# A change to a kernel

A Trainium2 kernel in raw Bass. Each change is traced through the code before it is run; then its result is given, and at the end why.

## The inputs

From the reference program:

~~~python
kernel_name = 'mk_macaron_d2_jaxref_r8_4f1001'
~~~

The reference program's inputs, by name, type and shape:

~~~text
L0_attn_hidden_states: float32 [4, 1024, 256]
L0_attn_Wq: float32 [2048, 256]
L0_attn_bq: float32 [2048]
L0_attn_Wk: float32 [512, 256]
L0_attn_bk: float32 [512]
L0_attn_Wv: float32 [512, 256]
L0_attn_bv: float32 [512]
L0_attn_Wo: float32 [256, 2048]
L0_ffn_weight: float32 [256, 256]
L0_ffn_bias: float32 [256]
L1_attn_w_qkv: float32 [256, 6144]
L1_attn_w_out: float32 [2048, 256]
L1_ffn_Wr: float32 [256, 1]
L1_ffn_br: float32 [1]
L1_ffn_W1: float32 [256, 1024]
L1_ffn_b1: float32 [1024]
L1_ffn_W2: float32 [1024, 256]
L1_ffn_b2: float32 [256]
~~~

## The kernel

This version passes the check below. Parts that the changes do not touch are left out, as marked.

~~~python
import concourse.bass as bass
from concourse import mybir
from contextlib import ExitStack
F32 = mybir.dt.float32
F32R = mybir.dt.float32r
BF16 = mybir.dt.bfloat16
ALU = mybir.AluOpType
ACT = mybir.ActivationFunctionType
AX = mybir.AxisListType
P = 128
B, S, D = 4, 1024, 256
KT = D // P
TB = S // P
NT = B * TB
H, HD = 16, 128
KVH = 4
GQ = H // KVH
CH = 512
NC = S // CH
TC = CH // P
# ... lines 21 to 28 left out
def split3(nc, out, ah, al, bh, bl, start, stop):
    nc.tensor.matmul(out, al, bh, start=start, stop=False)
    nc.tensor.matmul(out, ah, bh, start=False, stop=False)
    return nc.tensor.matmul(out, ah, bl, start=False, stop=stop)
FIRST, MID, LAST, TAIL, AHEAD = "first", "mid", "last", "tail", "ahead"
class Shared:
    def __init__(self, nc, ctx):
        def sb(name, shape, dt):
            return ctx.enter_context(nc.sbuf_tensor(name, shape, dt))
        self.x = sb("x_resident", [P, NT, D], F32)
        self.ident = sb("ident", [P, P], F32)
# ... lines 40 to 52 left out
    def sem(self, name):
        self.sems.append(self.nc.alloc_semaphore(name=name))
        return self.sems[-1]
# ... lines 56 to 59 left out
def aggregate(nc, dve, sh, s_mv, g, n=TB, lo=0):
    hi = lo + n
    mean_e, m2_e, mean_o, m2_o = (sh.stats[:, lo:hi, i] for i in (1, 2, 4, 5))
    nc.vector.tensor_tensor(sh.agg[:, 0, lo:hi], mean_e, mean_o, ALU.subtract).then_inc(s_mv, 1)
# ... lines 64 to 74 left out
class Ln:
    def __init__(self, sh, tag):
        self.stats, self.mv, self.eps, self.rstd = (sh.sem(f"{tag}_{n}") for n in ("stats", "mv", "eps", "rstd"))
def ln_rstd(nc, pool, sh, ln, g, n=TB, lo=0):
    at = slice(lo, lo + n)
# ... lines 80 to 83 left out
SC = float(HD) ** -0.5
# ... lines 85 to 87 left out
ROUTED_JOBS = {10: ("R", 0), 11: ("R", 1), 30: ("G", 0), 31: ("T", 0), 32: ("T", 1), 33: ("M1", 0), 34: ("M1", 1),
               35: ("M1", 2), 36: ("M1", 3), 37: ("HX", 0), 39: ("HX", 1), 41: ("M2", 0), 43: ("M2", 1), 45: ("M2", 2),
               47: ("M2", 3), 50: ("SC", 0), 51: ("SC", 1), 52: ("SC", 2), 53: ("SC", 3)}
QUANT_JOBS = {10: ("QT", 0), 12: ("QT", 1), 13: ("QP", 0), 14: ("QP", 1), 15: ("QP", 2), 16: ("QP", 3)}
TURN_JOBS = {5: ("X", 0), 6: ("X", 1), 7: ("X", 2), 8: ("X", 3)}
# ... lines 93 to 99 stand in the diff
class Plan:
    def __init__(self, begin, end, rows, chain, tail, banks, own):
        self.rows, self.banks = rows, banks
        self.at, self.first, self.last = {}, {}, {}
        t = begin
        for kind, b, earliest in chain:
            t = max(t, earliest)
            jobs, count = STEPS[kind]
            for s in range(count):
                while s in jobs and len(rows(t)) > 1:
# ... lines 110 to 113 left out
        for kind, b in tail:
# ... lines 115 to 117 left out
        self.begin, self.end = begin, t + 1
# ... lines 119 to 124 left out
        self.place, self.claim, self.high, self.by_dve, self.by_act, self.taker = {}, {}, {}, {}, {}, []
# ... lines 126 to 134 left out
        self.at[t] = kind, b, s
        self.first.setdefault((kind, b), t)
        self.last[kind, b] = t
# ... lines 138 to 140 left out
        kind, b, s = self.at[t]
# ... lines 142 to 148 left out
        self.claim[key] = len(self.taker)
        if kind in HIGHS:
# ... lines 151 to 154 left out
    def made(self, kind, v, part):
        return self.place[kind, v, part] + 1
class Chain:
# ... lines 158 to 176 left out
        self.before = sb("before", [P, P], F32)
# ... lines 178 to 189 left out
        self.zero, self.one = self.cols[:, 0:1], self.cols[:, 1:2]
# ... lines 191 to 203 left out
    def begin(self, sh, tag, plan, ps_job, tile):
        def sem(name):
            return sh.sem(f"{tag}_{name}")
        self.plan, self.ps_job, self.tile, self.own_emptied = plan, ps_job, tile, {}
        self.ln = Ln(sh, tag)
        self.made, self.high, self.taken, self.took = (sem(n) for n in ("made", "high", "taken", "took"))
        self.xs_set, self.w_hi, self.w_lo = sem("xs"), sem("w_hi"), sem("w_lo")
        self.q_xn, self.q_amax, self.q_sc, self.q_rec, self.q_qm, self.q_qb, self.q_bias, self.q_add = (
            sem(f"q_{n}") for n in ("xn", "amax", "scale", "rec", "qm", "qb", "bias", "add"))
        self.f_xn, self.f_dot, self.f_l, self.f_half, self.f_add, self.f_nm, self.f_e, self.f_cmp = (
            sem(f"f_{n}") for n in ("xn", "dot", "l", "half", "add", "nm", "e", "cmp"))
        self.f_part, self.f_rank, self.f_hot, self.f_sel, self.f_es, self.f_zs, self.f_zi, self.f_wt = (
            sem(f"f_{n}") for n in ("part", "rank", "hot", "sel", "es", "zs", "zi", "wt"))
        self.f_g, self.f_gh, self.f_gl, self.f_oh = (sem(f"f_{n}") for n in ("g", "gh", "gl", "oh"))
        self.f_ol = sem("f_ol")
# ... lines 219 to 229 left out
def wait_emptied(pe, c, n):
    if n >= c.plan.banks:
        by, count = c.plan.taker[n - c.plan.banks]
        pe.wait_ge({"act": c.took, "dve": c.taken, **c.own_emptied}[by], count)
def claim(pe, c, kind, v, part):
    wait_emptied(pe, c, c.plan.claim[kind, v, part])
# ... lines 236 to 246 left out
        kind, b, s = c.plan.at[t]
        for part, steps in ((W1, W1_STEPS), (W2, W2_STEPS)):
# ... lines 249 to 257 left out
def split_mlp(nc, pool, c, part, v, src):
    hi, lo = weight_unit(c, part, v)
    f, m = v // 8, v % 8 // 2
    if part == W1:
        pool.wait_ge(c.made, c.plan.made("G", f, 0) if m < 2 else c.plan.made("M1", f, m - 2))
    else:
        pool.wait_ge(c.made, c.plan.made("HX", f, 1) if m == 0 else c.plan.made("M2", f, m - 1))
    n = mlp_split(part, v)
    nc.gpsimd.tensor_tensor(hi, src, c.zero.to_broadcast([P, D]), ALU.add).then_inc(c.w_hi, 1)
    pool.wait_ge(c.w_hi, n)
    nc.gpsimd.tensor_tensor(lo, src, hi.bitcast(F32), ALU.subtract).then_inc(c.w_lo, 1)
# ... lines 269 to 280 left out
def pool_background(nc, pool, sh, c, t):
    if t not in c.plan.at:
        return
    kind, b, s = c.plan.at[t]
# ... lines 285 to 287 left out
    if kind in QUANT:
        if s == 6:
            pool.wait_ge(c.q_xn, TB * (n + 1))
            at = c.group(b, 0, TB)
            nc.gpsimd.tensor_tensor(at, at, sh.bias_half[:].unsqueeze(1).to_broadcast([P, TB, D]), ALU.add).then_inc(c.q_bias, 1)
        if 14 <= s < 18:
            j = s - 14
            pool.wait_ge(c.q_bias, n + 1)
            pool.wait_ge(c.taken, c.plan.by_dve["QP", n, j])
            at = c.group(b, 2 * j, 2 * j + 2)
            nc.gpsimd.tensor_tensor(at, at, c.half, ALU.add).then_inc(c.q_add, 1)
    if kind in ROUTED and s in HALVES:
        i = HALVES.index(s)
        pool.wait_ge(c.f_half, 4 * n + i + 1)
        at = c.group(b, 2 * i, 2 * i + 2)
        nc.gpsimd.tensor_tensor(at, c.half, at, ALU.add).then_inc(c.f_add, 1)
def act_evict(nc, act, c, t):
    if not c.plan.job(t - 1):
        return
    kind, v, part = c.plan.job(t - 1)
    if kind in ("QP", "M2", "SC"):
        return
    act.wait_ge(c.made, c.plan.made(kind, v, part))
    src = c.bank(kind, v, part)
    if kind == "QT":
        nc.scalar.activation(c.qT[:, 4 * part:4 * part + 4].rearrange("p t k d -> p (t k d)"), src[:].bitcast(BF16),
                             ACT.Copy).then_inc(c.took, 1)
    elif kind == "X":
        nc.scalar.activation(c.xh[:, v % 2, :, PAIR // 2 * part:PAIR // 2 * (part + 1)],
                             src[:].rearrange("p (k t) -> p k t", k=KT), ACT.Copy).then_inc(c.high, 1)
    elif kind == "R":
        nc.scalar.activation(c.row[:, part * CH:(part + 1) * CH], src[:], ACT.Copy).then_inc(c.took, 1)
    elif kind == "G":
        act.wait_ge(c.f_add, 4 * v + 4)
        nc.scalar.activation(c.fh, src[:, 0:D].rearrange("p (k t) -> p k t", k=KT), ACT.Copy).then_inc(c.high, 1)
    elif kind == "T":
        nc.scalar.activation(c.hotT[:, 4 * part:4 * part + 4, :].rearrange("p t d -> p (t d)"), src[:],
                             ACT.Copy).then_inc(c.took, 1)
    elif kind == "M1":
        nc.scalar.activation(c.hid[:, part * D:(part + 1) * D], src[:, 0:D], ACT.Copy).then_inc(c.took, 1)
# ... lines 328 to 340 left out
    kind, b, s = c.plan.at[t]
    n = c.plan.no[kind, b]
    if kind in QUANT:
# ... lines 344 to 353 left out
    if kind in ROUTED:
# ... lines 355 to 369 left out
    kind, v, part = c.plan.job(t - 1)
    b = c.plan.at[t - 1][1]
    if kind in ACT_TAKES:
        return
    src = c.bank(kind, v, part)
    if kind in ("X", "G"):
# ... lines 376 to 424 left out
def dve_compare(nc, dve, c, n, q):
    j, what = divmod(q, 3)
    own = c.logit[:, j:j + 1]
# ... lines 428 to 437 left out
def dve_background(nc, dve, sh, c, t):
    if t not in c.plan.at:
        return
    kind, b, s = c.plan.at[t]
# ... lines 442 to 452 left out
    if kind in QUANT:
# ... lines 454 to 466 left out
    if kind in ROUTED:
# ... lines 468 to 498 left out
        if s in (38, 40):
            i = (s - 38) // 2
            dve.wait_ge(c.f_gh, 2 * n + i + 1)
            nc.vector.tensor_tensor(c.gl[:, 4 * i:4 * i + 4, :], c.g, c.gh[:, 4 * i:4 * i + 4, :].bitcast(F32),
                                    ALU.subtract).then_inc(c.f_gl, 1)
        if s == 49:
            dve.wait_ge(c.f_oh, n + 1)
            nc.vector.tensor_tensor(c.ofl, c.o[:], c.ofh.bitcast(F32), ALU.subtract).then_inc(c.f_ol, 1)
def pe_background(nc, pe, sh, c, t):
    if not c.plan.job(t):
        return
    kind, v, part = c.plan.job(t)
# ... lines 511 to 541 left out
        last = nc.tensor.matmul(out[:, D:D + TB], c.one.to_broadcast([P, P]), c.ex[:], start=True, stop=True)
# ... lines 543 to 545 left out
    elif kind == "M1":
        pe.wait_ge(c.w_lo, mlp_split(W1, 8 * v + 2 * part + 1))
        if part == 0:
            pe.wait_ge(c.taken, c.plan.by_dve["G", v, 0])
# ... lines 550 to 570 left out
    last.then_inc(c.made, 1)
class KvWeights:
    def __init__(self, nc, sh, ctx):
        def sb(name, shape, dt):
            return ctx.enter_context(nc.sbuf_tensor(f"li_{name}", shape, dt))
        self.hi, self.lo = (sb(f"wkv_{part}", [P, KT, 2 * KVH * HD], F32R) for part in ("hi", "lo"))
        self.bias = sb("bkv", [P, 2 * KVH * HD], F32)
def first_layer_phase(nc, sh, c, kv, a):
    with ExitStack() as ctx:
        def sb(name, shape, dt):
            return ctx.enter_context(nc.sbuf_tensor(f"qa_{name}", shape, dt))
        def sem(name):
            return sh.sem(f"qa_{name}")
# ... lines 584 to 601 left out
        s_w, s_id, s_v, s_wt, s_const, s_small, s_kv, s_kvh, s_kvl = (
            sem(n) for n in ("w", "ident", "w_chain", "w_turned", "const", "small", "kv", "kv_hi", "kv_lo"))
        s_st, s_mv, s_eps, s_rstd, s_xn, s_amax, s_sc, s_rec, s_qm, s_qb, s_t, s_qT, s_acc, s_y, s_yb, s_x = (sem(n) for n in (
            "stats", "mv", "eps", "rstd", "xn", "amax", "scale", "rec", "qm", "qb", "t", "qT", "acc", "y", "ybias", "x"))
        sh.x_in = [sem(f"x_in{b}") for b in range(B)]
# ... lines 607 to 611 left out
        def _(sp):
# ... lines 613 to 618 left out
            sp.dma_start(kv.bias[:], a["lin_kv_b"].partition_broadcast(P)).then_inc(s_small, 16)
# ... lines 620 to 627 left out
        def _(pool):
            nc.gpsimd.memset(sh.ident[:], 0.0).then_inc(s_id, 1)
# ... lines 630 to 642 left out
            for i in range(TB // 2):
                x = sh.x[:, 2 * i:2 * i + 2, :]
                nc.gpsimd.tensor_tensor(x, x, sh.bias_half[:].unsqueeze(1).to_broadcast([P, 2, D]), ALU.add).then_inc(s_yb, 1)
# ... lines 646 to 651 left out
        def _(dve):
# ... lines 653 to 676 left out
            for h in range(2):
# ... lines 678 to 681 left out
                nc.vector.tensor_reduce(amax[:, at], xn[:, at, :], AX.X, ALU.max, apply_absolute_value=True).then_inc(s_amax, 1)
# ... lines 683 to 686 left out
            dve.wait_ge(s_kvh, 1)
            nc.vector.tensor_tensor(wl, w_raw, wh.bitcast(F32), ALU.subtract).then_inc(s_kvl, 1)
# ... lines 689 to 697 left out
        def _(act):
            act.wait_ge(s_kv, 16)
            nc.scalar.activation(wh, w_raw, ACT.Copy).then_inc(s_kvh, 1)
            for j in range(TB + 1):
                if j < TB:
                    if j % 4 == 0:
                        act.wait_ge(s_rec, j // 4 + 1)
                    nc.scalar.activation(qm[:, j, :], xn[:, j, :], ACT.Copy, scale=rec[:, j:j + 1], bias=MAGIC).then_inc(s_qm, 1)
                if j >= 1:
                    act.wait_ge(s_qm, j)
                    nc.scalar.activation(qb[:, j - 1, :], qm[:, j - 1, :], ACT.Copy, bias=-MAGIC).then_inc(s_qb, 1)
# ... lines 709 to 732 left out
                                            start=(k == 0), stop=(k == KT - 1))
                if j % 2:
                    last.then_inc(s_acc, 1)
LAG = 2
LOOP = 2 * H
# ... lines 738 to 762 stand in the diff
    m = t - LAG
    if 0 <= m < LOOP * B:
        for j in range(3):
# ... lines 766 to 775 stand in the diff
        for kind, v, part in rows.get(t, []):
            if kind == "KV":
                kv_time[t] = len(kv_time), v, part
    made_time = {}
    for t in range(BEGIN, END + LAG):
        for kind, v, part in rows.get(t, []):
            if kind == "MADE":
                made_time[t] = 2 * v + part
    with ExitStack() as ctx:
        def sb(name, shape, dt):
            return ctx.enter_context(nc.sbuf_tensor(f"li_{name}", shape, dt))
        def pair(name, shape):
            return sb(f"{name}_hi", shape, F32R), sb(f"{name}_lo", shape, F32R)
        def sem(name):
            return sh.sem(f"li_{name}")
        xh, xl = c.xh, c.xl
        xs = sb("xn", [P, 2, PAIR], F32)
        wh, wl, bkv = kv.hi, kv.lo, kv.bias
        z = sb("z", [P, 3, 2 * PK], F32)
# ... lines 795 to 801 stand in the diff
        wo_raw = sb("wo_raw", [P, CH], F32)
        woh, wol = pair("wo", [P, CH])
        wq_raw = sb("wq_raw", [P, 2, KT * HD], F32)
        wqh, wql = pair("wq", [P, 2, KT * HD])
        wq_kept = nc.dram_tensor("li_wq_kept", (H, 2, P, KT * HD), F32).ap()
        wo_kept = nc.dram_tensor("li_wo_kept", (2 * KVH, 2, P, CH), F32).ap()
        bias_in = sb("bias_in", [P, H], F32)
        bias = sb("bias", [P, 2, H], F32)
        norm = sb("norm", [P, TC], F32)
        rnorm = sb("rnorm", [P, TC], F32)
# ... lines 812 to 822 stand in the diff
        s_wq_kept, s_wq_back = ([sem(f"{n}{i}") for i in range(2)] for n in ("wq_kept", "wq_back"))
        s_wo_kept, s_wo_back = sem("wo_kept"), sem("wo_back")
        s_q, s_uq, s_eq, s_f, s_ph, s_pl, s_y, s_norm, s_rn, s_x, s_y3, s_x3 = (sem(n) for n in (
            "q", "uq", "eq", "f", "ph", "pl", "y", "norm", "rn", "x", "y3", "x3"))
        s_raw = [sem("raw0"), sem("raw1")]
        s_split = sem("split")
# ... lines 829 to 836 stand in the diff
        def q_step(t):
            return 0 <= t < END
        def y_step(t):
            return LAG <= t < END + LAG
        def x_tile_of(m, j):
            return sh.x[:, m // LOOP * TB + m % 2 * TC + j, :]
        def ready(dve, kind, b):
            if kind == "QA":
                dve.wait_ge(sh.x_in[b], 16)
            if kind == "QB":
# ... lines 847 to 855 stand in the diff
                if hh >= 2:
                    sp.wait_ge(s_wql, hh - 1)
                sp.dma_start(wq_raw[:, hh % 2, :], a["lin_q_w"][hh, :, :]).then_inc(s_wq[hh % 2], 16)
            def keep_wq(hh):
                sp.wait_ge(s_wql, hh + 1)
                sp.dma_start(wq_kept[hh, 0], wqh[:, hh % 2, :].bitcast(F32)).then_inc(s_wq_kept[hh % 2], 16)
                sp.dma_start(wq_kept[hh, 1], wql[:, hh % 2, :].bitcast(F32)).then_inc(s_wq_kept[hh % 2], 16)
            def fetch_wq(hh):
                if hh == H:
                    sp.wait_ge(s_wq_kept[0], 32 * (H // 2))
                    sp.wait_ge(s_wq_kept[1], 32 * (H // 2))
                sp.wait_ge(s_q, 2 * hh - 2)
                sp.dma_start(wqh[:, hh % 2, :].bitcast(F32), wq_kept[hh % H, 0]).then_inc(s_wq_back[hh % 2], 16)
                sp.dma_start(wql[:, hh % 2, :].bitcast(F32), wq_kept[hh % H, 1]).then_inc(s_wq_back[hh % 2], 16)
# ... lines 870 to 878 left out
            def fetch_wo(i):
                if i == 2 * KVH:
                    sp.wait_ge(s_wo_kept, 32 * 2 * KVH)
                sp.wait_ge(c.made, made("MADE", (i - 1) // 2, (i - 1) % 2))
                sp.dma_start(woh[:].bitcast(F32), wo_kept[i % (2 * KVH), 0]).then_inc(s_wo_back, 16)
                sp.dma_start(wol[:].bitcast(F32), wo_kept[i % (2 * KVH), 1]).then_inc(s_wo_back, 16)
# ... lines 885 to 910 left out
        def _(pool):
            n = 0
            def split_wq(hh):
# ... lines 914 to 921 left out
                nc.gpsimd.tensor_tensor(wql[:, par, :], wq_raw[:, par, :], wqh[:, par, :].bitcast(F32),
                                        ALU.subtract).then_inc(s_wql, 1)
            pool.wait_ge(s_bias_in, 16)
            nc.gpsimd.tensor_tensor(bias[:, 0, :], c.zero.to_broadcast([P, H]), bias_in[:], ALU.subtract).then_inc(s_bias, 1)
            nc.gpsimd.tensor_tensor(bias[:, 1, :], bias_in[:], c.one.to_broadcast([P, H]), ALU.add).then_inc(s_bias, 1)
            split_wq(0)
            for t in range(BEGIN, plan.end):
                if q_step(t - 1):
                    k = t - 1
                    pool.wait_ge(s_ph, k + 1)
                    nc.gpsimd.tensor_tensor(pl[:, k % (LAG + 1), :], f[:, k % 2, :], ph[:, k % (LAG + 1), :].bitcast(F32),
                                            ALU.subtract).then_inc(s_pl, 1)
                if y_step(t - 1):
                    m = t - 1 - LAG
                    pool.wait_ge(s_y3, m + 1)
                    x = x_tile_of(m, 3)
                    nc.gpsimd.tensor_tensor(x, ybuf[:, m % 2, :], x, ALU.add).then_inc(s_x3, 1)
# ... lines 939 to 945 stand in the diff
                if made_time.get(t + 1, 2 * KVH) < 2 * KVH:
                    i = made_time[t + 1]
                    pool.wait_ge(s_woh, i + 1)
                    nc.gpsimd.tensor_tensor(wol[:], wo_raw[:], woh[:].bitcast(F32), ALU.subtract).then_inc(s_wol, 1)
                for part, v in mlp_pieces(c, t):
                    pool.wait_ge(s_raw[n % 2], 16 * (n // 2) + 16)
                    split_mlp(nc, pool, c, part, v, raw[:, n % 2, :])
                    nc.gpsimd.sem_inc(s_split, 1)
                    n += 1
                if t + 3 in NORM_FIRST:
                    ln_rstd(nc, pool, sh, ln, NORM_FIRST.index(t + 3), TB, TB)
                pool_background(nc, pool, sh, c, t)
        @block.scalar
        def _(act):
            def evict(t):
                for kind, v, part in rows.get(t - 1, []):
                    if kind == "KV":
                        continue
                    act.wait_ge(c.made, made(kind, v, part))
                    src = c.bank(kind, v, part)
# ... lines 966 to 991 stand in the diff
                    if t >= 2:
                        act.wait_ge(s_pl, t - 1)
                    nc.scalar.activation(f[:, t % 2, :], c.own_bank(("QUERY", t)), ACT.Relu, scale=-1.0,
                                         bias=bias[:, 0, t // 2 % H:t // 2 % H + 1]).then_inc(s_uq, 1)
                    act.wait_ge(s_uq, t + 1)
                    nc.scalar.activation(f[:, t % 2, :], f[:, t % 2, :], ACT.Exp, scale=-1.0).then_inc(s_eq, 1)
                if y_step(t):
                    act.wait_ge(s_y, t - LAG + 1)
                    if t > LAG:
                        act.wait_ge(s_rn, t - LAG)
                    for own, banks in out_banks(t - LAG):
                        last = nc.scalar.activation(norm[:, own], ps[:, banks, D], ACT.Copy, bias=ATT_EPS)
                    last.then_inc(s_norm, 1)
                if t - 1 in kv_time:
                    k, v, i = kv_time[t - 1]
                    act.wait_ge(c.taken, by_dve["KV", v, i])
                    nc.scalar.activation(ekk[:, k % 2, :], z[:, k % 3, 0:PK], ACT.Relu, scale=-1.0).then_inc(s_ek, 1)
                    act.wait_ge(s_ek, 2 * k + 1)
                    nc.scalar.activation(ekk[:, k % 2, :], ekk[:, k % 2, :], ACT.Exp, scale=-1.0).then_inc(s_ek, 1)
# ... lines 1011 to 1019 stand in the diff
                    act.wait_ge(s_rn, m + 1)
                    if m >= 2:
                        act.wait_ge(s_x3, m - 1)
                    nc.scalar.activation(ybuf[:, m % 2, :], c.own_bank(("OUT", m, 3))[:, 0:D], ACT.Copy, scale=rnorm[:, 3:4]).then_inc(s_y3, 1)
                if made_time.get(t + 1, 2 * KVH) < 2 * KVH:
                    i = made_time[t + 1]
                    act.wait_ge(s_wo, 16 * i + 16)
                    if i:
                        act.wait_ge(s_wo_kept, 32 * i)
                        act.wait_ge(c.made, made("MADE", (i - 1) // 2, (i - 1) % 2))
                    nc.scalar.activation(woh[:], wo_raw[:], ACT.Copy).then_inc(s_woh, 1)
        @block.vector
        def _(dve):
            def evict(t):
                for kind, v, part in rows.get(t - 1, []):
                    src = c.bank(kind, v, part)
                    if kind == "KV":
                        k = kv_time[t - 1][0]
                        dve.wait_ge(c.made, made(kind, v, part))
                        if k >= 3:
                            dve.wait_ge(s_kl, k - 2)
                        at = v % 2 * 2 * PK
                        nc.vector.tensor_tensor(z[:, k % 3, :], src[:], bkv[:, at:at + 2 * PK], ALU.add).then_inc(c.taken, 1)
                        continue
                    dve.wait_ge(c.high, high[kind, v, part])
                    if kind == "N":
# ... lines 1046 to 1058 stand in the diff
                                                ALU.subtract).then_inc(c.taken, 1)
            def normalise(t):
                for b, first in enumerate(NORM_FIRST):
                    s = t - first + 5
                    if 0 <= s < 3:
                        if s == 0 and b >= 1:
                            dve.wait_ge(c.q_add, 4 * plan.no["QA", b] + 4)
# ... lines 1066 to 1070 left out
                if t + 1 in NORM_AT:
# ... lines 1072 to 1074 left out
                    if part >= 2:
                        dve.wait_ge(c.made, made("N", b, part - 2))
                    elif b:
                        dve.wait_ge(c.made, made("N", b - 1, part + 2))
                    for j in range(2):
                        layernorm_tile(nc, sh, xs[:, part % 2, j * D:(j + 1) * D], sh.x[:, b * TB + 2 * part + j, :],
                                       TB + 2 * part + j).then_inc(s_xs, 1)
# ... lines 1082 to 1087 stand in the diff
                    zk = z[:, k % 3, 0:PK]
                    nc.vector.scalar_tensor_tensor(zk, zk, 1.0, ekk[:, k % 2, :], ALU.add, ALU.max).then_inc(s_phik, 1)
                normalise(t)
                dve_background(nc, dve, sh, c, t)
                if q_step(t):
                    dve.wait_ge(s_eq, t + 1)
                    nc.vector.scalar_tensor_tensor(f[:, t % 2, :], c.own_bank(("QUERY", t)), bias[:, 1, t // 2 % H:t // 2 % H + 1], f[:, t % 2, :],
                                                   ALU.add, ALU.max).then_inc(s_f, 1)
                if y_step(t):
                    m = t - LAG
# ... lines 1098 to 1103 left out
                    for j in range(3):
                        x = x_tile_of(m, j)
                        nc.vector.scalar_tensor_tensor(x, c.own_bank(("OUT", m, j))[:, 0:D], rnorm[:, j:j + 1], x, ALU.mult, ALU.add).then_inc(s_x, 1)
        @block.tensor
        def _(pe):
            def job(kind, v, part):
                out = claim(pe, c, kind, v, part)
                if kind == "N":
                    pe.wait_ge(s_xs, TB * v + 2 * part + 2)
                    for j in range(2):
                        for k in range(KT):
                            last = nc.tensor.transpose(out[:, k * 2 * P + j * P:k * 2 * P + (j + 1) * P],
                                                       xs[:, part % 2, j * D + k * P:j * D + (k + 1) * P], sh.ident[:])
                elif kind == "KV":
                    b, p = divmod(v, 2)
                    if p == 0 and part % 2 == 0:
                        pe.wait_ge(c.taken, by_dve["N", b, part // 2])
                    ts, ws = slice(part * P, (part + 1) * P), slice(p * 2 * PK, (p + 1) * 2 * PK)
# ... lines 1122 to 1138 stand in the diff
                    else:
# ... lines 1140 to 1146 stand in the diff
                        pe.wait_ge(s_wql, t // 2 + 1)
                    elif t % 2 == 0:
                        pe.wait_ge(s_wq_back[t // 2 % 2], 32 * (t // 2 // 2 - H // 2 + 1))
                    wait_emptied(pe, c, plan.claim["QUERY", t])
                    ts = slice((t % 2) * CH, (t % 2 + 1) * CH)
                    for k in range(KT):
                        ws = slice(k * HD, (k + 1) * HD)
                        last = split3(nc, c.own_bank(("QUERY", t)), wqh[:, t // 2 % 2, ws], wql[:, t // 2 % 2, ws],
                                      xh[:, t // LOOP % 2, k, ts], xl[:, t // LOOP % 2, k, ts], start=(k == 0), stop=(k == KT - 1))
                    last.then_inc(s_q, 1)
                if y_step(t):
                    m = t - LAG
                    head = m // 2 % H
                    pe.wait_ge(s_pl, m + 1)
                    if m % 4 == 0:
                        pe.wait_ge(c.taken, by_dve["MADE", m // LOOP * KVH + head // GQ, head // 2 % 2])
                    for j in range(TC):
                        wait_emptied(pe, c, plan.claim["OUT", m, j])
                        ts = slice(j * P, (j + 1) * P)
# ... lines 1166 to 1171 stand in the diff
UNITS = B * H
RING = 4
SLOTS = TB * UNITS
XS = 3
def head_jobs(u):
    own, nxt, last = 0 <= u < UNITS, u + 1 < UNITS, u >= 1
    if u < 0:
        return [(0, "K", 0, 0, False), (1, "K", 0, 1, False), (4, "V", 0, 0, False), (5, "Q", 0, 0, False),
                (6, "V", 0, 1, False), (7, "Q", 0, 1, False)]
    rows = []
    if nxt:
        rows += [(0, "K", u + 1, 0, False), (1, "K", u + 1, 1, False)]
    if u % 2 == 0 and own and u:
        rows += [(1, "V", u // 2, 1, True)]
    if last:
        rows += [(2, "Y", u - 1, 0, False), (3, "Y", u - 1, 1, False)]
# ... lines 1188 to 1202 left out
def attention_rows(heads, t):
    rows = []
# ... lines 1205 to 1218 left out
def attention_phase(nc, sh, c, a, out):
    WK, WQ, WV, WO = range(4)
    heads = {u: head_jobs(u) for u in range(-1, UNITS + 1)}
    plan = Plan(0, SLOTS + TB, lambda t: attention_rows(heads, t),
                [("QB", 1, 4), ("FA", 1, 0), ("X", 1, 0), ("QB", 2, 0), ("FA", 2, 0), ("X", 2, 0), ("FB", 0, TB * H + TB),
                 ("QB", 3, 0), ("FA", 3, 0), ("X", 3, 0), ("FB", 1, 2 * TB * H + TB), ("FB", 2, 3 * TB * H + TB)], [], 3, turns_at)
    made, high, by_dve, by_act = plan.made, plan.high, plan.by_dve, plan.by_act
    w_in = a["attn_w"]
    with ExitStack() as ctx:
        def sb(name, shape, dt):
            return ctx.enter_context(nc.sbuf_tensor(f"at_{name}", shape, dt))
        def pair(name, shape):
            return sb(f"{name}_hi", shape, F32R), sb(f"{name}_lo", shape, F32R)
        def sem(name):
            return sh.sem(f"at_{name}")
# ... lines 1234 to 1248 left out
        ps_job = [ctx.enter_context(nc.psum_tensor(f"at_ps_job{i}", [P, CH], F32)) for i in range(3)]
        s_spill, s_back = sem("spill"), sem("back")
        s_raw = [sem(f"raw{i}") for i in range(RING)]
        s_wh, s_split = [sem(f"wh{i}") for i in range(4)], sem("split")
        s_w = [sem(f"w{i}") for i in range(4)]
        s_score, s_max, s_exp, s_rinv = (sem(n) for n in ("score", "max", "exp", "rinv"))
        s_pT, s_ph, s_pl = (sem(n) for n in ("pT", "ph", "pl"))
        s_o, s_oh, s_ol = (sem(n) for n in ("o", "oh", "ol"))
        s_out = sem("out")
# ... lines 1258 to 1262 left out
        (f_w, f_whi, f_xn, f_dot, f_l, f_half, f_x, f_row, f_cmp, f_prank, f_rank, f_hot, f_peak, f_e, f_sel, f_es) = (sem(f"last_{n}") for n in (
            "w", "w_hi", "xn", "dot", "l", "half", "x", "row", "cmp", "prank", "rank", "hot", "peak", "e", "sel", "es"))
        (f_tA, f_hotT, f_got, f_fh, f_fl, f_z, f_zs, f_zi, f_wt, f_hid, f_hide, f_hx, f_g, f_gh, f_gl, f_m2, f_o, f_oh, f_ol, f_sc,
         f_out) = (sem(f"last_{n}") for n in (
# ... lines 1267 to 1285 left out
        def ready(dve, kind, b):
            if kind == "QB" and b == 3:
                dve.wait_ge(s_back, 16)
            if kind == "FB":
                dve.wait_ge(c.taken, by_dve["Y", b * H + H - 1, 3])
# ... lines 1291 to 1321 left out
        def _(sp):
# ... lines 1323 to 1327 left out
            for t in range(plan.begin, plan.end):
# ... lines 1329 to 1333 left out
                for b in range(B - 1):
                    if t == plan.last["FB", b]:
                        sp.wait_ge(c.taken, by_dve["SC", plan.no["FB", b], 3])
# ... lines 1337 to 1344 left out
            sp.wait_ge(s_out, 16 * (B - 1 + TB // 2))
        @block.gpsimd
        def _(pool):
            nil = c.zero.to_broadcast([P, D])
            nil3 = c.zero.unsqueeze(1).to_broadcast([P, KT, HD])
            n = 0
            def split(part, v):
                src, none = raw[:, n % RING, :], nil
                pool.wait_ge(s_raw[n % RING], 16 * (n // RING) + 16)
                if part in (W1, W2):
                    split_mlp(nc, pool, c, part, v, src)
                    nc.gpsimd.sem_inc(s_split, 1)
                    return
                if part in (LAST_W1, LAST_W2):
# ... lines 1359 to 1370 left out
                    nc.gpsimd.tensor_tensor(lo, src, hi.bitcast(F32), ALU.subtract).then_inc(f_w, 1)
                    pool.wait_ge(f_w, k)
                    nc.gpsimd.sem_inc(s_split, 1)
                    return
                if part == WV:
                    hi, lo = (w[:, :, (v % 2) * HD:(v % 2 + 1) * HD] for w in (wvh, wvl))
                    src, none = src.rearrange("p (k d) -> p k d", k=KT), nil3
                    if v >= 2:
                        pool.wait_ge(c.made, made("V", v // 2 - 1, 3))
                else:
                    at = min(part, 2)
                    hi, lo = wh[:, at, :], wl[:, at, :]
                    if v >= 1:
                        kind, last = {WK: ("K", 1), WQ: ("Q", 1), WO: ("Y", 3)}[part]
                        pool.wait_ge(c.made, made(kind, v - 1, last))
                nc.gpsimd.tensor_tensor(hi, src, none, ALU.add).then_inc(s_wh[part], 1)
                pool.wait_ge(s_wh[part], v + 1)
                nc.gpsimd.tensor_tensor(lo, src, hi.bitcast(F32), ALU.subtract).then_inc(s_w[part], 1)
                pool.wait_ge(s_w[part], v + 1)
                nc.gpsimd.sem_inc(s_split, 1)
# ... lines 1391 to 1480 left out
        def _(dve):
# ... lines 1482 to 1536 left out
            def last_compare(j, n):
                own = c.logit[:, j:j + 1]
# ... lines 1539 to 1778 left out
def build(nc, a, out):
    with ExitStack() as ctx:
        sh = Shared(nc, ctx)
        c = Chain(nc, sh, lambda name, shape, dt: ctx.enter_context(nc.sbuf_tensor(f"ch_{name}", shape, dt)))
        with ExitStack() as linear:
            kv = KvWeights(nc, sh, linear)
# ... lines 1785 to 1824 left out
~~~

## The check

Each version is built for the chip and then run in the instruction-level simulator with its race detector on. The run must end, and the outputs must be finite and agree with the reference within bounds. A version can fail by a data race, a semaphore race, a deadlock, NaN or inf, wrong values, a read of memory that it has not written, or a refusal by the build. The simulator fills memory that was never written with NaN and refuses most reads of bytes that still belong to an earlier tile. The race detector takes semaphore waits and drains, with what follows from them, as order. Queue order serves between TensorE's matmuls and transposes, except in the row-tile case below; on another engine it does not order a compute instruction's write after an earlier compute instruction's read, whatever the distance. It also counts as data races, when nothing orders them, two engines on one PSUM bank and 32-partition quadrant, reads included; two matmuls from different row tiles of one tiling mode into one bank and quadrant; and two Pool instructions in which different Q7 cores both read or both write the same 16 partitions, the cores being counted from each operand's start partition. A wait on an engine's compute instruction covers its earlier compute instructions. Most reads of SBUF or PSUM bytes last written under another tensor's name are refused, padding included.

## Change 1, to the kernel above

~~~diff
--- before.py
+++ after.py
@@ -93,7 +93,7 @@
 STEPS = {"QA": (QUANT_JOBS, 18), "QB": (QUANT_JOBS, 18), "FA": (ROUTED_JOBS, 55), "FB": (ROUTED_JOBS, 55), "X": (TURN_JOBS, 10)}
 QUANT, ROUTED = ("QA", "QB"), ("FA", "FB")
 ACT_TAKES = ("QT", "R", "T", "M1", "HX")
-HIGHS = ("K", "Q", "V", "X", "G", "N", "SUM", "TURN", "MADE")
+HIGHS = ("K", "Q", "V", "X", "G", "N", "TURN", "MADE")
 W1, W2 = "W1", "W2"
 LAST_W1, LAST_W2 = "LAST_W1", "LAST_W2"
 W1_STEPS, W2_STEPS = (31, 32, 34, 35), (40, 42, 44, 46)
@@ -738,25 +738,31 @@
 MW = D + 2
 KW = 2 * CH // 4
 PK = 2 * HD
-KROW = 2 * PK + 2
-NORM_FIRST = [-17] + [LOOP * (b - 1) + 11 for b in range(1, B)]
+CHUNK = HD + 2
+KROW = 4 * CHUNK
+KVR = 6
+BANKS = 7
+NORM_FIRST = [-17, 11] + [LOOP * (b - 1) + 1 for b in range(2, B)]
 NORM_AT = {first + 2 * part: (b, part) for b, first in enumerate(NORM_FIRST) for part in range(4)}
+def kv_steps(v):
+    b, p = divmod(v, 2)
+    if p == 0 and b < 2:
+        return [(LOOP - H - 1 if b else -H) + i for i in range(TB)]
+    return [LOOP * b + H * p - 23 + 2 * i for i in range(TB)]
 def linear_rows():
-    rows = {}
-    for b in range(B):
-        for p in range(2):
-            t = LOOP * b - H * (1 - p)
-            for i in range(TB):
-                rows.setdefault(t + i, []).append(("KV", 2 * b + p, i))
-            for j in range(2):
-                g = KVH * b + 2 * p + j
-                rows.setdefault(t + 11 + j, []).append(("SUM", g, 0))
-                rows.setdefault(t + 13 + j, []).append(("TURN", g, 0))
-                for i in range(2):
-                    rows.setdefault(t + 15 + 4 * j + 2 * i, []).append(("MADE", g, i))
+    rows, sums = {}, {}
+    for v in range(2 * B):
+        steps = kv_steps(v)
+        for i, t in enumerate(steps):
+            rows.setdefault(t, []).append(("KV", v, i))
+            sums[t + 5] = v, i
+        done = steps[-1] + 5
+        rows.setdefault(done + 2, []).append(("TURN", v, 0))
+        for i in range(4):
+            rows.setdefault(done + 4 + 2 * i, []).append(("MADE", 2 * v + i // 2, i % 2))
     for t, (b, part) in NORM_AT.items():
         rows.setdefault(t, []).append(("N", b, part))
-    return rows
+    return rows, sums
 def step_claims(t):
     if 0 <= t < LOOP * B:
         yield ("QUERY", t), "phi", t + 1
@@ -766,10 +772,10 @@
             yield ("OUT", m, j), "x", 3 * m + j + 1
         yield ("OUT", m, 3), "y3", m + 1
 def linear_attention_phase(nc, sh, c, kv, a):
-    rows = linear_rows()
+    rows, sums = linear_rows()
     BEGIN, END = NORM_FIRST[0] - 6, LOOP * B
     plan = Plan(BEGIN, END + LAG + 2, lambda t: rows.get(t, []),
-                [("QA", 1, -18), ("QA", 2, 0), ("QA", 3, 0), ("QB", 0, LOOP + LAG + 2), ("FA", 0, 0), ("X", 0, 3 * LOOP + 1)], [], 8, step_claims)
+                [("QA", 1, -18), ("QA", 2, 0), ("QA", 3, 0), ("QB", 0, LOOP + LAG + 2), ("FA", 0, 0), ("X", 0, 3 * LOOP + 1)], [], BANKS, step_claims)
     made, high, by_dve = plan.made, plan.high, plan.by_dve
     kv_time = {}
     for t in range(BEGIN, END):
@@ -795,7 +801,8 @@
         ekk = sb("ekk", [P, 2, PK], F32)
         f = sb("f", [P, 2, CH], F32)
         ph, pl = pair("phi", [P, LAG + 1, CH])
-        kvh, kvl = pair("kv", [P, TB, KROW])
+        nil = sb("nil", [P, P], F32R)
+        kvh, kvl = pair("kv", [P, KVR, KROW])
         kvs = sb("kvs", [P, 2, HD], F32)
         kvTh, kvTl = pair("kvT", [P, 2, HD])
         mh, ml = pair("m", [P, H, MW])
@@ -812,11 +819,12 @@
         ybuf = sb("ybuf", [P, 2, D], F32)
         raw = sb("raw", [P, 2, D], F32)
         ps = ctx.enter_context(nc.psum_tensor("li_ps", [P, 8, CH], F32))
-        c.begin(sh, "lc", plan, [ps[:, i, :] for i in range(8)], lambda b: TB * b)
+        c.begin(sh, "lc", plan, [ps[:, i, :] for i in range(BANKS)], lambda b: TB * b)
         c.first_x = 0
         ln = Ln(sh, "li")
         s_ones = sem("ones")
         s_xs, s_ek, s_phik, s_kvh, s_kl, s_kvs = (sem(n) for n in ("xs", "ek", "phik", "kvh", "kl", "kvs"))
+        s_tile, s_den, s_sum_out = (sem(n) for n in ("tile", "den", "sum_out"))
         s_wo, s_woh, s_wol = (sem(n) for n in ("wo", "woh", "wol"))
         s_wq = [sem("wq0"), sem("wq1")]
         s_wqh, s_wql, s_bias_in, s_bias = (sem(n) for n in ("wqh", "wql", "bias_in", "bias"))
@@ -829,8 +837,8 @@
         c.own_emptied = {"phi": s_f, "x": s_x, "y3": s_y3}
         block = ctx.enter_context(nc.Block())
         def out_banks(m):
-            at = plan.claim["OUT", m, 0] % 8
-            n = min(TC, 8 - at)
+            at = plan.claim["OUT", m, 0] % BANKS
+            n = min(TC, BANKS - at)
             yield slice(0, n), slice(at, at + n)
             if n < TC:
                 yield slice(n, TC), slice(0, TC - n)
@@ -847,9 +855,13 @@
                 dve.wait_ge(s_x, 3 * LOOP)
                 dve.wait_ge(s_x3, LOOP)
         c.ready = ready
-        def old_sums(eng, v):
-            if v:
-                eng.wait_ge(c.made, made("SUM", 2 * v - 1, 0))
+        chunks = lambda kvx, k: kvx[:, k % KVR, :].rearrange("p (c w) -> p c w", c=4)
+        acc = ps[:, BANKS, :]
+        acc_window = [slice(2 * CHUNK, 2 * CHUNK + D), slice(KROW - D, KROW)]
+        acc_kv = [acc[:, 0:HD], acc[:, 2 * D - CHUNK:2 * D - 2]]
+        acc_den = [acc[:, HD:CHUNK], acc[:, 2 * D - 2:2 * D]]
+        def sums_end(t):
+            return sums[t][0] if t in sums and sums[t][1] == TB - 1 else None
         @block.sync
         def _(sp):
             def load_wq(hh):
@@ -939,7 +951,8 @@
                 if t - 3 in kv_time:
                     k, v, i = kv_time[t - 3]
                     pool.wait_ge(s_kvh, k + 1)
-                    nc.gpsimd.tensor_tensor(kvl[:, i, 0:2 * PK], z[:, k % 3, :], kvh[:, i, 0:2 * PK].bitcast(F32),
+                    nc.gpsimd.tensor_tensor(chunks(kvl, k)[:, :, 0:HD], z[:, k % 3, :].rearrange("p (c d) -> p c d", c=4),
+                                            chunks(kvh, k)[:, :, 0:HD].bitcast(F32),
                                             ALU.subtract).then_inc(s_kl, 1)
                 if t % 2 == 0 and 0 <= t < 2 * H - 2:
                     split_wq(t // 2 + 1)
@@ -966,26 +979,31 @@
                     if kind == "N":
                         nc.scalar.activation(xh[:, v % 2, :, 2 * P * part:2 * P * (part + 1)],
                                              src[:].rearrange("p (k t) -> p k t", k=KT), ACT.Copy).then_inc(c.high, 1)
-                    elif kind == "SUM":
-                        g = v % KVH
-                        nc.scalar.activation(kvs[:, g % 2, :], src[:, (g % 2) * HD:(g % 2 + 1) * HD], ACT.Copy).then_inc(s_kvs, 1)
-                        nc.scalar.activation(mh[:, GQ * g:GQ * (g + 1), D:MW], src[:, PK:PK + 2].unsqueeze(1).to_broadcast([P, GQ, 2]),
-                                             ACT.Copy).then_inc(c.high, 1)
                     elif kind == "TURN":
-                        nc.scalar.activation(kvTh[:, v % 2, :], src[:, 0:HD], ACT.Copy).then_inc(c.high, 1)
+                        nc.scalar.activation(kvTh[:].rearrange("p j d -> p (j d)"), src[:, 0:2 * HD], ACT.Copy).then_inc(c.high, 1)
                     else:
                         at = GQ * (v % KVH) + 2 * part
                         nc.scalar.activation(mh[:, at:at + 2, 0:D], src[:].rearrange("p (a d) -> p a d", a=2),
                                              ACT.Copy).then_inc(c.high, 1)
-            for t in range(TB):
-                nc.scalar.activation(kvh[:, t, 2 * PK:KROW], c.one.to_broadcast([P, 2]), ACT.Copy).then_inc(s_ones, 1)
-                nc.scalar.activation(kvl[:, t, 2 * PK:KROW], c.zero.to_broadcast([P, 2]), ACT.Copy).then_inc(s_ones, 1)
+            nc.scalar.activation(nil[:], c.zero.to_broadcast([P, P]), ACT.Copy).then_inc(s_ones, 1)
+            for k in range(KVR):
+                for j in (2, 3):
+                    nc.scalar.activation(chunks(kvh, k)[:, j, HD:CHUNK], c.one.to_broadcast([P, 2]), ACT.Copy).then_inc(s_ones, 1)
+                    nc.scalar.activation(chunks(kvl, k)[:, j, HD:CHUNK], c.zero.to_broadcast([P, 2]), ACT.Copy).then_inc(s_ones, 1)
             for t in range(BEGIN, plan.end):
                 if q_step(t - 1):
                     act.wait_ge(s_f, t)
                     nc.scalar.activation(ph[:, (t - 1) % (LAG + 1), :], f[:, (t - 1) % 2, :], ACT.Copy).then_inc(s_ph, 1)
                 evict(t)
                 act_evict(nc, act, c, t)
+                if sums_end(t - 1) is not None:
+                    v = sums_end(t - 1)
+                    act.wait_ge(s_tile, TB * (v + 1))
+                    for j in range(2):
+                        g = 2 * (v % 2) + j
+                        nc.scalar.activation(kvs[:, j, :], acc_kv[j], ACT.Copy).then_inc(s_kvs, 1)
+                        nc.scalar.activation(mh[:, GQ * g:GQ * (g + 1), D:MW], acc_den[j].unsqueeze(1).to_broadcast([P, GQ, 2]),
+                                             ACT.Copy).then_inc(s_den, 1)
                 if q_step(t):
                     act.wait_ge(s_q, t + 1)
                     act.wait_ge(s_bias, 2)
@@ -1011,9 +1029,10 @@
                 if t - 2 in kv_time:
                     k, v, i = kv_time[t - 2]
                     act.wait_ge(s_phik, k + 1)
-                    if i == 0:
-                        old_sums(act, v)
-                    nc.scalar.activation(kvh[:, i, 0:2 * PK], z[:, k % 3, :], ACT.Copy).then_inc(s_kvh, 1)
+                    if k >= KVR:
+                        act.wait_ge(s_tile, k - KVR + 1)
+                    nc.scalar.activation(chunks(kvh, k)[:, :, 0:HD], z[:, k % 3, :].rearrange("p (c d) -> p c d", c=4),
+                                         ACT.Copy).then_inc(s_kvh, 1)
                 act_background(nc, act, c, t)
                 if y_step(t):
                     m = t - LAG
@@ -1046,13 +1065,9 @@
                         at = (slice(None), v % 2, slice(None), slice(2 * P * part, 2 * P * (part + 1)))
                         nc.vector.tensor_tensor(xl[at], src[:].rearrange("p (k t) -> p k t", k=KT), xh[at].bitcast(F32),
                                                 ALU.subtract).then_inc(c.taken, 1)
-                    elif kind == "SUM":
-                        at = (slice(None), slice(GQ * (v % KVH), GQ * (v % KVH + 1)), slice(D, MW))
-                        nc.vector.tensor_tensor(ml[at], src[:, PK:PK + 2].unsqueeze(1).to_broadcast([P, GQ, 2]),
-                                                mh[at].bitcast(F32), ALU.subtract).then_inc(c.taken, 1)
                     elif kind == "TURN":
-                        nc.vector.tensor_tensor(kvTl[:, v % 2, :], src[:, 0:HD], kvTh[:, v % 2, :].bitcast(F32),
-                                                ALU.subtract).then_inc(c.taken, 1)
+                        nc.vector.tensor_tensor(kvTl[:].rearrange("p j d -> p (j d)"), src[:, 0:2 * HD],
+                                                kvTh[:].rearrange("p j d -> p (j d)").bitcast(F32), ALU.subtract).then_inc(c.taken, 1)
                     else:
                         at = (slice(None), slice(GQ * (v % KVH) + 2 * part, GQ * (v % KVH) + 2 * part + 2), slice(0, D))
                         nc.vector.tensor_tensor(ml[at], src[:].rearrange("p (a d) -> p a d", a=2), mh[at].bitcast(F32),
@@ -1082,6 +1097,14 @@
             for t in range(BEGIN, plan.end):
                 evict(t)
                 dve_evict(nc, dve, sh, c, t)
+                if sums_end(t - 1) is not None:
+                    v = sums_end(t - 1)
+                    for j in range(2):
+                        g = 2 * (v % 2) + j
+                        dve.wait_ge(s_den, 2 * v + 2)
+                        at = (slice(None), slice(GQ * g, GQ * (g + 1)), slice(D, MW))
+                        nc.vector.tensor_tensor(ml[at], acc_den[j].unsqueeze(1).to_broadcast([P, GQ, 2]), mh[at].bitcast(F32),
+                                                ALU.subtract).then_inc(s_sum_out, 1)
                 if t - 2 in kv_time:
                     k = kv_time[t - 2][0]
                     dve.wait_ge(s_ek, 2 * k + 2)
@@ -1122,17 +1145,12 @@
                     for k in range(KT):
                         last = split3(nc, out[:], xh[:, b % 2, k, ts], xl[:, b % 2, k, ts], wh[:, k, ws], wl[:, k, ws],
                                       start=(k == 0), stop=(k == KT - 1))
-                elif kind == "SUM":
-                    pe.wait_ge(s_kl, TB * (v // 2 + 1))
-                    ds = slice((v % 2) * HD, (v % 2 + 1) * HD)
-                    for t in range(TB):
-                        last = split3(nc, out[:, 0:PK + 2], kvh[:, t, ds], kvl[:, t, ds], kvh[:, t, PK:], kvl[:, t, PK:],
-                                      start=(t == 0), stop=(t == TB - 1))
                 elif kind == "TURN":
-                    pe.wait_ge(s_kvs, v + 1)
-                    last = nc.tensor.transpose(out[:, 0:HD], kvs[:, v % 2, :], sh.ident[:])
+                    pe.wait_ge(s_kvs, 2 * v + 2)
+                    for j in range(2):
+                        last = nc.tensor.transpose(out[:, j * HD:(j + 1) * HD], kvs[:, j, :], sh.ident[:])
                 else:
-                    pe.wait_ge(c.taken, by_dve["TURN", v, 0])
+                    pe.wait_ge(c.taken, by_dve["TURN", v // 2, 0])
                     i = 2 * v + part
                     if i < 2 * KVH:
                         pe.wait_ge(s_wol, i + 1)
@@ -1140,7 +1158,19 @@
                         pe.wait_ge(s_wo_back, 32 * (i - 2 * KVH + 1))
                     last = split3(nc, out[:], kvTh[:, v % 2, :], kvTl[:, v % 2, :], woh[:], wol[:], start=True, stop=True)
                 last.then_inc(c.made, 1)
-            pe.wait_ge(s_ones, 2 * TB)
+            def add_sums(v, i):
+                k = TB * v + i
+                pe.wait_ge(s_kl, k + 1)
+                if i == 0:
+                    pe.wait_ge(s_sum_out, 2 * v)
+                    nc.tensor.matmul(acc, nil[:], nil[:].unsqueeze(1).to_broadcast([P, 4, P]), start=True, stop=False)
+                for j in range(2):
+                    own = slice(j * CHUNK, j * CHUNK + HD)
+                    last = split3(nc, acc[:, j * D:(j + 1) * D], kvh[:, k % KVR, own], kvl[:, k % KVR, own],
+                                  kvh[:, k % KVR, acc_window[j]], kvl[:, k % KVR, acc_window[j]],
+                                  start=False, stop=(i == TB - 1 and j == 1))
+                last.then_inc(s_tile, 1)
+            pe.wait_ge(s_ones, 4 * KVR + 1)
             for t in range(BEGIN, plan.end):
                 if q_step(t):
                     if t % 2 == 0 and t // 2 < H:
@@ -1166,6 +1196,8 @@
                         last = split3(nc, c.own_bank(("OUT", m, j))[:, 0:MW], ph[:, m % (LAG + 1), ts], pl[:, m % (LAG + 1), ts],
                                       mh[:, head, :], ml[:, head, :], start=True, stop=True)
                     last.then_inc(s_y, 1)
+                if t in sums:
+                    add_sums(*sums[t])
                 for kind, v, part in rows.get(t, []):
                     job(kind, v, part)
                 pe_background(nc, pe, sh, c, t)
~~~

### Trace

1. Hunks in order.
- `HIGHS` loses "SUM".
- Constants and schedule: `KROW` becomes 520, six kv slots, `BANKS` 7, new `NORM_FIRST`, `kv_steps`, and a `sums` map.
- The plan gets 7 banks.
- New `nil`; `kvh/kvl` are [P, 6, 520].
- `c.begin` takes banks 0–6; semaphores `s_tile`, `s_den`, `s_sum_out` are added.
- `out_banks` works modulo 7.
- `old_sums` goes; `acc` (bank 7) and its windows arrive.
- Pool writes `kvl` in chunks.
- ACT: SUM eviction goes, TURN is doubled, ones and `nil` are filled, sums are evicted, `kvh` is written under `s_tile`.
- DVE: SUM goes, TURN is doubled, the denominator low part is added.
- PE: SUM goes, TURN makes two transposes, MADE's wait is re-indexed, `add_sums` is new.

2. Schedule by hand, H=16, LOOP=32. KV steps:
- v=0: -16..-9
- v=1: -7..7 by 2
- v=2: 15..22
- v=3: 25..39 by 2
- v=4: 41..55
- v=5: 57..71
- v=6: 73..87
- v=7: 89..103

No step holds two KV, and v rises with t, so `kv_time` gives k = 8v+i, which is what `add_sums` assumes with `k = TB * v + i`. `sums` runs -11..-4, -2..12, 20..27, 30..44, 46..60 and so on to 94..108. No key collides.

3. Do the windows select the right columns? Chunks start at 0, 130, 260, 390. `acc_window[0]` is 260..516: V0, two ones, then 126 columns of V1. Hence acc 0:128 is the K0/V0 sum and 128:130 the denominator. `acc_window[1]` is 264..520: V1 starts at offset 126, so acc 382:510 holds it and 510:512 the ones. `acc_kv[1]` is 512-130=382 to 510. The numbers agree.

4. Are all bytes read written? Matmuls read chunks 0 and 1 columns 0:128, and chunks 2 and 3 entirely. Data come from the chunked writes; columns 128:130 of chunks 2 and 3 come from the fills with `for j in (2, 3)`. The unwritten pads of chunks 0 and 1 are outside 260..520 and outside `own`. The fill count is 6·2·2+1=25, and PE waits `4 * KVR + 1` = 25.

5. Accumulation flags. The `nil` matmul has `start=True` over all 512 columns: it clears the bank's bits, sets them and writes zero. Both column ranges then add with `start=False`, never clearing each other, as the Trainium skill's PSUM page requires of groups sharing a bank × quadrant. Is its operand legal? The moving operand is [P,4,128], 512 elements, matching acc's 512, one bank, F32R both sides. Its 3-D shape against a 2-D output is the one form not seen elsewhere in the printed lines; the element count agrees.

6. Bank 7 conflicts. ACT reads acc after `s_tile` ≥ 8(v+1), the last matmul. DVE reads after `s_den` ≥ 2v+2, the last of ACT's four reads. PE's next `nil` write waits `s_sum_out` ≥ 2v, both DVE reads of v-1. Three engines are fully chained. Bank 7 is outside `ps[:, i, :] for i in range(BANKS)`.

7. Slot reuse in `kvh/kvl`. For k≥6 ACT waits `s_tile` ≥ k-5, so tile k-6 has been consumed. Middle trip k=8: tile 2 must be finished. It is issued at -14+5=-9, and ACT writes k=8 at -7+2=-5. Pool's `kvl` write waits `s_kvh` ≥ k+1, behind that wait, and its own read of the old `kvh` was covered by the PE wait on `s_kl`. Closed.

8. `kvs` and `kvT` are reused once per v. ACT writes `kvs` for v=1 after `s_tile` 16; TURN 0 at -2 precedes that final tile at 12 on PE, and MATMULs complete in program order by the Trainium skill's TensorE page. `kvTh` for v=1 is written after TURN 1 (step 14); MADE of v=0 ran at 0, 2, 4, 6 on PE. DVE's old read was awaited by MADE through `by_dve["TURN", v // 2, 0]`. Group 2v+j uses `kvTh[:, v % 2, :]` with its own v, which is j.

9. `mh/ml` denominators. Is a batch overwritten while being read? v=2 writes heads 0..7 at step 28; OUT of batch 0 for them ran at 2..17. v=3 writes heads 8..15 at 45; reads ran 18..33. v=4 at 61 against 34..49, v=5 at 77 against 50..65. ACT's `s_tile` wait follows those PE reads, and DVE's `s_den` wait follows ACT. New values reach PE through `c.taken` of MADE, issued later on DVE; ACT's denominator writes precede MADE's `c.high`, which DVE awaits. DVE reads old `mh` before `s_sum_out`, so the ACT rewrite is ordered too.

10. MADE before use: (0,0) at step 0, OUT 0 at 2; (2,0) at 16, OUT 16 at 18; (4,0) at 31, OUT 32 at 34; (14,0) at 112, OUT 112 at 114. PE takes `c.taken` at the next step's eviction, so no wait looks forward.

11. Earlier normalisation. N(2) is at 33, 35, 37, 39 and rewrites `xh` slot 0; batch 0 queries end at 31 and its KV at 7. N(3) at 65 rewrites slot 1: queries end at 63, KV at 39. `normalise` for b=2 starts at 28 and needs `q_add` of QA 2. QA 1 fills -18..-1; QA 2 starts at 0, stalls at 15..18 and 20 where two rows stand, and ends near 22. QA 3 ends near 43, before step 60. The line advancing t is left out; this is the evident reading. KV v=2 part 2 at 17 needs N(1,1) at 13; part 6 at 21 needs N(1,3) at 17.

12. Can 7 banks deadlock? Step 33 claims QUERY, four OUT, MADE, N and KV: eight. The last one needs QUERY 33 emptied by `s_f`, and neither ACT nor DVE at step 33 needs a row of step 33 before that. Other steps reach back to earlier evictions. Jobs wait out steps with more than one row, giving seven claims at most. `out_banks` wraps at 7 consistently.

13. `add_sums` waits at step t(k)+5 for Pool's step t(k)+3. First tile of v=4 at 46 needs DVE's `s_sum_out` from step 45, which depends on ACT at 45 and PE at 44. No cycle. Space shrinks: `kv` falls from 32896 to 24960 bytes, `nil` adds 512.

14. Weighing: no printed line leaves an access unordered. The riskiest new access is the shared accumulator bank 7, closed by `pe.wait_ge(s_sum_out, 2 * v)` behind `s_den` and `s_tile`. Residual doubt lies in the builder's view of the `nil` broadcast and in unseen Plan lines. The expected outcome is a pass.

Verdict before the run: it passes the check (chance of passing: 78 in 100).

### Result

The version passed the check. It also gave the right result on a Trainium2 chip.

## Why change 1 passed

A near version failed with a data race:

~~~text
PsumBankConflict: PSUM bank conflict (core 0): Activation READ(li_ps) and the earlier PE WRITE(li_ps) both use PSUM bank 7, partitions 0-31, and nothing orders them: the earlier instruction is PE instruction #183 and engine Activation is only synchronized with PE instructions through #173.
Prior Instruction I-6641 :  PE Matmult out=[dt.float32@li_ps_set+3840:[[4096, 128], [1, 256]]] in=[dt.float32r@li_kv_lo_set+784:[[3120, 128], [1, 256]], dt.float32r@li_kv_hi_set+650:[[3120, 128], [1, 128]]] start_tensor_calc=False stop_tensor_calc=True tile_size=(128, 128) tile_position=(0, 0)  update:S[li_tile]++1
[cut]
~~~

From that version to this one:

~~~diff
--- before.py
+++ after.py
@@ -825,5 +825,5 @@
         s_ones = sem("ones")
         s_xs, s_ek, s_phik, s_kvh, s_kl, s_kvs = (sem(n) for n in ("xs", "ek", "phik", "kvh", "kl", "kvs"))
-        s_tile, s_sum, s_den, s_sum_out = (sem(n) for n in ("tile", "sum", "den", "sum_out"))
+        s_tile, s_den, s_sum_out = (sem(n) for n in ("tile", "den", "sum_out"))
         s_wo, s_woh, s_wol = (sem(n) for n in ("wo", "woh", "wol"))
         s_wq = [sem("wq0"), sem("wq1")]
@@ -999,5 +999,5 @@
                 if sums_end(t - 1) is not None:
                     v = sums_end(t - 1)
-                    act.wait_ge(s_sum, v + 1)
+                    act.wait_ge(s_tile, TB * (v + 1))
                     for j in range(2):
                         g = 2 * (v % 2) + j
@@ -1102,5 +1102,5 @@
                     for j in range(2):
                         g = 2 * (v % 2) + j
-                        dve.wait_ge(s_den, 2 * v + j + 1)
+                        dve.wait_ge(s_den, 2 * v + 2)
                         at = (slice(None), slice(GQ * g, GQ * (g + 1)), slice(D, MW))
                         nc.vector.tensor_tensor(ml[at], acc_den[j].unsqueeze(1).to_broadcast([P, GQ, 2]), mh[at].bitcast(F32),
@@ -1171,6 +1171,4 @@
                                   start=False, stop=(i == TB - 1 and j == 1))
                 last.then_inc(s_tile, 1)
-                if i == TB - 1:
-                    nc.tensor.sem_inc(s_sum, 1)
             pe.wait_ge(s_ones, 4 * KVR + 1)
             for t in range(BEGIN, plan.end):
~~~

Bank 7 holds the running sum. PE writes it, then ACT and DVE read it, so the hand-over is where it could most easily break. Here `last.then_inc(s_tile, 1)` sits on the final matmul of each tile. ACT's `act.wait_ge(s_tile, TB * (v + 1))` therefore waits for the completion of tile 7 of v.

The near version waited on `s_sum`, raised by a separate `nc.tensor.sem_inc(s_sum, 1)` after that matmul. The PSUM page states the deciding rule: sequencer-only instructions wait for earlier ones to be dispatched, not completed, and the increment belongs on the producing instruction. The message agrees: Activation reads bank 7 while synchronized with PE only through #173, and the writer is #183. That writer carries `update:S[li_tile]++1`, the very count ACT did not await. Its output offset 3840 is 7·512+256, the second half of `acc`, with `stop_tensor_calc=True`. Its inputs lie in slot 1, which fits k = 7, likely the end of v = 0.

The `s_den` line also matters. With `2 * v + j + 1`, DVE could read bank 7 for j = 0 while ACT still read j = 1. `2 * v + 2` puts DVE after both denominator copies. That second conflict was not run by itself. PE re-enters only after `pe.wait_ge(s_sum_out, 2 * v)`.

The trace in hindsight. The forecast was right, and step 6 decided it: it chained PE, ACT and DVE on bank 7 through `s_tile`, `s_den` and `s_sum_out`. It did not say that the `s_tile` increment rides on the matmul itself; the near version had that increment too, but made ACT wait on the separate `s_sum`.

Step 12 is false at "Other steps reach back to earlier evictions". Steps 35 and 37 also carry QUERY, four OUT, MADE, N and KV, eight claims each; the same-step emptying by `s_f` closes them as it does at 33.

Step 11 rested on the left-out line that advances t, and steps 12 and 14 partly on unseen `Plan` lines. The result settles the open doubt of steps 5 and 14: the build accepted the `nil` broadcast against a 2-D output.

To carry over. When a PSUM accumulator is handed from PE to another engine, check that the awaited increment is attached to the last matmul, a later one or a drain, rather than to a separate `sem_inc` with no covering wait or drain before it. When two other engines read that bank, check that the second waits for the first one's last read.
